# A change to a kernel

A Trainium2 kernel in raw Bass. Each change is traced through the code before it is run; then its result is given, and at the end why.

## The inputs

From the reference program:

~~~python
kernel_name = 'mk_sandwich_d1_jaxref_r4_6f48b5'
~~~

The reference program's inputs, by name, type and shape:

~~~text
L0_attn_x: float32 [4, 1024, 256]
L0_attn_w1: float32 [256, 256]
L0_attn_w2: float32 [256, 256]
L0_attn_w3: float32 [256, 256]
L0_attn_conv_w: float32 [256, 1, 3]
L0_attn_conv_b: float32 [256]
L0_attn_A_w: float32 [512, 256]
L0_attn_A_b: float32 [512]
L0_attn_B_w: float32 [512, 256]
L0_attn_B_b: float32 [512]
L0_attn_C_w: float32 [256, 512]
L0_attn_C_b: float32 [256]
L0_attn_D_w: float32 [256, 256]
L0_attn_D_b: float32 [256]
L0_attn_dl_w: float32 [512, 256]
L0_attn_dl_b: float32 [512]
L0_ffn_ln_gamma: float32 [256]
L0_ffn_ln_beta: float32 [256]
L0_ffn_router_w: float32 [256, 8]
L0_ffn_gate_up_w: float32 [8, 256, 2048]
L0_ffn_down_w: float32 [8, 1024, 256]
L0_ffn_shared_gate_up_w: float32 [256, 512]
L0_ffn_shared_down_w: float32 [256, 256]
~~~

## The kernel

This version passes the check below. Parts that the changes do not touch are left out, as marked.

~~~python
import concourse.bass as bass
from concourse import mybir
from contextlib import ExitStack
F32 = mybir.dt.float32
F32R = mybir.dt.float32r
I32 = mybir.dt.int32
ALU = mybir.AluOpType
ACT = mybir.ActivationFunctionType
AX = mybir.AxisListType
P = 128
B, L, D, H = 4, 1024, 256, 512
E, F, FS, K = 8, 1024, 256, 2
T = B * L
DC, HC, FC, SC = D // P, H // P, F // P, FS // P
HALF = 512
HT = HALF // P
LT = L // P
TT = T // P
EPS = 1e-5
CLIP = 10.0
LINEAR = 16.0
DL_AT, A_AT, B_AT = 0, DC * H, DC * 2 * H
C_AT = DC * 3 * H
DD_AT = C_AT + HC * D
W_COLS = DD_AT + DC * D
W1_AT, W2_AT, W3_AT = 0, DC * D, 2 * DC * D
RT_AT = 3 * DC * D
F_COLS = RT_AT + DC * E
SGU_AT, SDN_AT = 0, DC * 2 * FS
S_COLS = SDN_AT + SC * D
V_CW, V_CB = 0, 3 * DC
V_AB = V_CB + DC
V_BB, V_DLB = V_AB + HC, V_AB + 2 * HC
V_CDB = V_DLB + HC
V_G, V_BE = V_CDB + 2 * DC, V_CDB + 3 * DC
V_COLS = V_BE + DC
G = 256
GT = G // P
NG = (T * K + E * (G - 1)) // G
CW = 4 * P + D
MAXG = T // G + 1
CAP = T + G
ROW = D + 4
ID, CODE, SECOND, MORE = D, D + 1, D + 2, D + 3
SPARE = E * CAP
WB = E * FC // B
WS = 3
X_AT, H_AT, D_AT, R_AT = 16, 0, 16, 16
GUW = 2 * 4 * P
XS = 5
def mixer(nc, x, w_e, w_s, weights, full, consts, shared, xs_dram, x1_dram, acc_dram, fill, vec, ident,
          tok_id, pad, zeros, neg_half, tables, group_expert, group_change, group_row, group_code, out):
    with ExitStack() as ctx:
        def sb(name, shape, dt=F32):
            return ctx.enter_context(nc.sbuf_tensor(name, shape, dt))
        def sem(name):
            return ctx.enter_context(nc.semaphore(name))
        w_both = sb("w_both", [P, 2 * W_COLS + HALF // 8], F32R)
        xs_hi = sb("xs_hi", [P, DC, L], F32R)
        xs_lo = sb("xs_lo", [P, DC, L], F32R)
        h_hi = [sb(f"h_hi{i}", [P, HC, HALF], F32R) for i in range(2)]
        h_lo = [sb(f"h_lo{i}", [P, HC, HALF], F32R) for i in range(2)]
        x_in = sb("x_in", [P, LT, D])
        u = sb("u", [P, DC, L + 2])
# ... lines 65 to 102 left out
        both_flat = sb("both", [P, E * LT])
# ... lines 104 to 106 left out
        before = sb("before", [P, P])
# ... lines 108 to 112 left out
        ones = sb("ones", [P, HALF])
        w_hi, w_lo = w_both[:, 0:W_COLS], w_both[:, W_COLS:2 * W_COLS]
        start_row, limits, group_no, number = tables
        star = sb("star", [P, 3], I32)
# ... lines 117 to 125 left out
        banks = [ctx.enter_context(nc.psum_tensor(f"bank{i}", [P, HALF], F32)) for i in range(8)]
# ... lines 127 to 154 left out
        carried_a, carried_h = sem("carried_a"), sem("carried_h")
        h_hi_ready, h_lo_ready = sem("h_hi_ready"), sem("h_lo_ready")
        s_done, s_ready = sem("s_done"), sem("s_ready")
        g_done, g_ready, z_ready = sem("g_done"), sem("g_ready"), sem("z_ready")
# ... lines 159 to 169 left out
        def free(engine, what):
            if what == "x_ps":
                engine.wait_ge(yn_ready, 2 * B + 1)
            elif what == "gu_ps":
                engine.wait_ge(s_hid, 4 * B)
            elif what == "down_ps":
                engine.wait_ge(s_out, 4 * B)
                engine.wait_ge(slots_ready, B + 2)
            elif what == "xg":
                engine.wait_ge(s_done, 4 * B + 2)
                engine.wait_ge(cv_ready, 4 * B + 2)
            elif what == "gate":
                engine.wait_ge(xs_lo_ready, 4 * B)
                engine.wait_ge(plan_ready, 1)
            elif what == "x1":
                engine.wait_ge(x1_stored, 16 + 32 * B)
            elif what == "acc":
                engine.wait_ge(ends_cleared, 16 * (E + 2))
                for i in range(2):
                    for f in range(2):
                        engine.wait_ge(s_stored[i][f], 16 * sum(buf_of(k) == i for k in range(2 * B)))
        flat = lambda v: v.rearrange("p a b -> p (a b)")
        quad = lambda v: v.rearrange("p (a b c) -> p a b c", a=2, b=2)
        xs_flat = [flat(v[:, :, :]) for v in (xs_hi, xs_lo)]
        d_base = (FC - 2) * GUW + D_AT
        gu_ring = [w_both[:, f * GUW:(f + 1) * GUW] for f in range(FC - 2)] + [v[:, 0:GUW] for v in xs_flat]
        d_ring = [w_both[:, d_base + f * 2 * D:d_base + (f + 1) * 2 * D] for f in range(FC - 2)]
        d_ring += [v[:, GUW + D_AT:GUW + D_AT + 2 * D] for v in xs_flat]
        u_flat, cv_flat, x_flat = flat(u[:, :, :]), flat(cv[:, :, :]), flat(x_in[:, :, :])
        x_home = [flat(v[:, :, :])[:, X_AT:X_AT + 2 * DC * G] for v in h_hi]
        h_home = [flat(v[:, :, :])[:, H_AT:H_AT + 4 * G] for v in h_lo]
        by_tile = lambda v: v.rearrange("p (t d) -> p t d", d=D)
        acc = [by_tile(flat(xnt[:, k, :, :])) for k in range(XS)] + [by_tile(x_flat[:, k * TC * D:(k + 1) * TC * D]) for k in range(2)]
        acc += [by_tile(flat(s[:, :, :]))]
        x1 = [by_tile(flat(v[:, :, :])[:, k * TC * D:(k + 1) * TC * D]) for v in (e_raw, e_high) for k in range(2)]
        homes = (gu_ring, d_ring, quad(u_flat[:, R_AT:R_AT + 2 * GT * ROW]), quad(x_home[0]), quad(x_home[1]),
                 u_flat[:, R_AT + 2 * GT * ROW:R_AT + 2 * GT * ROW + DC * G].rearrange("p (c g) -> p c g", g=G),
                 cv_flat[:, 0:4 * G].rearrange("p (i g) -> p i g", g=G),
                 h_home[0].rearrange("p (i g) -> p i g", g=G), h_home[1].rearrange("p (i g) -> p i g", g=G),
                 quad(cv_flat[:, 4 * G:4 * G + 2 * GT * D]), acc, x1, flat(xr[:, :, :]))
        e_sync, e_gpsimd, e_tensor, e_scalar, e_vector = experts(
            nc, ctx, w_s, xs_dram, acc_dram, x1_dram, out, group_expert, group_change, group_row, group_code, vec, ident, neg_half,
            homes, banks, star, free)
        block = ctx.enter_context(nc.Block())
        raw_w = xnt[:, :, :, :].rearrange("p s c l -> p (s c l)")
        y_n = g[:, :, :].rearrange("p c l -> p (c l)").rearrange("p (t d) -> p t d", d=D)
        LINKS = 17 + 2 * K
        UNITS = [(half, j) for half in range(2) for j in range(HC)]
        NU = len(UNITS)
        xt = cv
        counts = banks[5][:, LT * E:(LT + 2) * E]
        hid = [t[:, :, :] for t in (h, delta)]
        sh = [[a_cum[:, :].rearrange("p (t d) -> p t d", d=D), bx[:, :].rearrange("p (t d) -> p t d", d=D)],
              [x_in[:, 0:2, :], x_in[:, 2:4, :]]]
        def round_of(b, half):
            return (b, 0, LT) if b < B - 1 else (b + half, half * HT, HT)
        def hid_of(k):
            return hid[0 if k < B - 1 else k % 2]
        def buf_of(k):
            return 0 if k < B - 1 else k % 2
        def sh_of(k):
            return sh[buf_of(k)]
        def used(k):
            return 16 * sum(buf_of(i) == buf_of(k) for i in range(k))
        ORDER = {
            "sync":
# ... lines 236 to 239 left out
                "n10/3 xr1/3 n11/3 rw/3 st1/3 n12/3 sh/3 n13/3 n14/3 n15/3 sh/4 sh/5 ww/3 sh/6",
            "tensor":
                "t0/0 t1/0 t2/0 t3/0 u0/0 u1/0 u2/0 u3/0 dl0/0 dl1/0 A0/0 A1/0 dl2/0 dl3/0 b0/0 A2/0 b1/0 A3/0 A4/0 dl4/0 dl5/0 "
                "b2/0 A5/0 dl6/0 b3/0 A6/0 dl7/0 b4/0 d0.0/0 d0.1/0 b5/0 A7/0 d0.2/0 d0.3/0 b6/0 b7/0 d0.4/0 d0.5/0 t0/1 t1/1 "
# ... lines 244 to 307 left out
        def run(name, stages):
            for word in ORDER[name].split():
                stage, b = word.split("/")
                kind = stage.rstrip("0123456789.")
                stages[kind](int(b), *(int(i) for i in stage[len(kind):].split(".") if i))
        def W(hi_lo, at, c, width, lo=0, n=P):
            return hi_lo[:, at + c * width + lo:at + c * width + lo + n]
        @block.sync
        def _(sp):
            rows_of_star, weights_of_star, other_groups = e_sync(sp)
            def load_x(b, half):
                sp.dma_start(x_in[:, half * HT:(half + 1) * HT, :], x[b, rows_of(half), :].rearrange("(t p) d -> p t d", p=P)
                             ).then_inc(x_loaded[half], 16)
            def passed(semaphore, value):
                sp.wait_ge(semaphore, value)
                sp.sem_inc(sp_seen, 1)
            def rows_of(half):
                return slice(half * HALF, (half + 1) * HALF)
            def load_xr(b, half):
                k = b * 2 + half
                passed(x1_stored, k * 16 + 16)
                passed(n2_ready, k + 1)
                sp.dma_start(xr[:, :, :], x[b, rows_of(half), :].rearrange("(t p) d -> p t d", p=P)).then_inc(xr_loaded, 16)
            def store_x1(b, half):
                passed(x1_ready, b * 2 + half + 1)
                sp.dma_start(x1_dram[b, rows_of(half), :].rearrange("(t p) d -> p t d", p=P), xr[:, :, :]).then_inc(x1_stored, 16)
            def store_shared(k):
                for f in range(2):
                    rows = slice(k * HALF + f * 2 * P, k * HALF + (f + 1) * 2 * P)
                    sp.wait_ge(s_out, 2 * k + f + 1)
                    sp.dma_start(acc_dram[rows, :].rearrange("(t p) d -> p t d", p=P), sh_of(k)[f]).then_inc(s_stored[buf_of(k)][f], 16)
            def load_raw(c):
                sp.dma_start(e_raw[:, c % WS, :], w_e[c // FC, c % FC, :, :]).then_inc(e_raw_loaded[c % WS], 16)
            def next_chunk(b, n):
                c = b * WB + n
                slot = c % WS
                ahead = c + WS - 1
                if ahead < B * WB:
                    if c > 0:
                        sp.wait_ge(e_stored[ahead % WS], ahead // WS * 32)
                    load_raw(ahead)
                sp.wait_ge(e_lo_made, b * WB + n + 1)
                to = w_s[b * 2 + n // FC, n % FC, :, :]
                sp.dma_start(to[:, 0:CW], e_high[:, slot, :]).then_inc(e_stored[slot], 16)
                sp.dma_start(to[:, CW:2 * CW], e_raw[:, slot, :]).then_inc(e_stored[slot], 16)
            def load_weights(to, at, src, chunks, loaded):
                sp.dma_start(to[:, at:at + chunks * src.shape[1]].rearrange("p (c n) -> p c n", c=chunks),
                             src.rearrange("(c p) n -> p c n", p=P)).then_inc(loaded, 16)
# ... lines 356 to 371 left out
            def spare_rows(b):
                sp.wait_ge(consts_made, 2)
                sp.dma_start(xs_dram[SPARE:SPARE + G, :].rearrange("(p m) d -> p (m d)", p=P), spare).then_inc(ends_cleared, 16)
                sp.wait_ge(start_made, 1)
                sp.dma_start(acc_dram[T:T + G, :].rearrange("(p m) d -> p (m d)", p=P), zeros[:, 0:GT * D]).then_inc(ends_cleared, 16)
            def next_x(b, half):
                passed(t1_done, (b - 1) * 4 + 2 * half + 2)
                load_x(b, half)
            def first_rows(b):
                sp.wait_ge(star_ready, 1)
                sp.wait_ge(cv_ready, 4 * B + 2)
                for half in range(2):
                    sp.wait_ge(scattered[half], (B - 1) * 16 * HT * K)
                rows_of_star(b)
                rows_of_star(b, 1)
            def first_weights(b):
                sp.wait_ge(s_done, 4 * B + 2)
                for i in range(WS):
                    sp.wait_ge(e_stored[i], 32 * ((B * WB - 1 - i) // WS + 1))
                weights_of_star()
# ... lines 392 to 404 left out
        def _(pe):
            first_turn, all_groups = e_tensor(pe)
            def product(out, hi, lo, x_hi, x_lo, first, last):
                nc.tensor.matmul(out, hi, x_hi, start=first, stop=False)
                nc.tensor.matmul(out, hi, x_lo, start=False, stop=False)
                return nc.tensor.matmul(out, lo, x_hi, start=False, stop=last)
            def full(out, w, x, first, last):
                return nc.tensor.matmul(out, w, x, start=first, stop=last)
# ... lines 413 to 424 left out
            def u_product(b, n):
                half, o = n // 2, n % 2
                cols = slice(half * HALF, (half + 1) * HALF)
                if b == 0 and n == 0:
                    pe.wait_ge(w_full_loaded[0], 16)
                pe.wait_ge(xt_ready, b * 4 + 2 * half + 2)
                for c in range(DC):
                    i = full(banks[n][:, :], W(w_full, W1_AT, c, D, o * P), xt[:, c, cols], c == 0, c == DC - 1)
                i.then_inc(u_done, 1)
            def unit_product(b, n, at, bank, done):
                half, j = UNITS[n]
                cols = slice(half * HALF, (half + 1) * HALF)
                if b == 0 and n == 0:
                    pe.wait_ge(w_lo_ready, at // (DC * H) + 1)
                for c in range(DC):
                    if n in (0, HC):
                        pe.wait_ge(xs_lo_ready, b * 4 + 2 * half + c + 1)
                    i = product(banks[bank][:, :], W(w_hi, at, c, H, j * P), W(w_lo, at, c, H, j * P),
                                xs_hi[:, c, cols], xs_lo[:, c, cols], c == 0, c == DC - 1)
                i.then_inc(done, 1)
            def dl_unit(b, n):
                if n == 0:
                    pe.wait_ge(u_copied, b * 4 + 4)
                if b > 0 and n < 2:
                    pe.wait_ge((s_clipped, s_hid)[n], 2 * b)
                pe.wait_ge(delta_ready, b * NU + n + 1)
                unit_product(b, n, DL_AT, n % 2, dl_done)
            def a_unit(b, n):
                if n == 0:
                    pe.wait_ge(u_copied, b * 4 + 4)
                if b > 0 and n < 2:
                    pe.wait_ge((s_clipped, s_hid)[n], 2 * b)
                pe.wait_ge(da_ready, b * NU + n + 1)
                unit_product(b, n, A_AT, 2 + n % 2, a_done)
            def b_unit(b, n):
                pe.wait_ge(bx_ready, b * NU + n + 2)
                if n == 0 and b > 0:
                    pe.wait_ge(s_out, 2 * b)
                unit_product(b, n, B_AT, 4, b_done)
            def d_stage(b, half, d):
# ... lines 465 to 508 left out
                if d in (7, 8):
                    c = d - 7
                    if c == 0:
                        pe.wait_ge(n2_ready, k + 2)
                        pe.wait_ge(slots_ready, b + 1 if b < B - 1 else b + half + 1)
                        if half == 1:
                            pe.wait_ge(xnt_ready, 2 * k)
# ... lines 516 to 532 left out
                if d == 11:
# ... lines 534 to 537 left out
                    nc.tensor.matmul(counts[:, 0:E], before[:, :], count[:, :], start=True, stop=True)
                    nc.tensor.matmul(counts[:, E:2 * E], ones[:, 0:P], count[:, :], start=True, stop=True).then_inc(counts_done, 1)
            def sh_gate(k, f):
                if f == 0:
# ... lines 542 to 552 left out
            def sh_down(k, f):
                pe.wait_ge(s_hid, 2 * k + 2)
                if k or f:
                    pe.wait_ge(s_out, 2 * k + f)
                for t in range(2):
                    toks = slice((2 * f + t) * P, (2 * f + t + 1) * P)
                    for c in range(SC):
                        i = full(banks[4][:, t * D:(t + 1) * D], hid_of(k)[:, c, toks], W(w_sh, SDN_AT, c, D, 0, D),
                                 c == 0, c == SC - 1)
                i.then_inc(sd_done, 1)
# ... lines 563 to 566 left out
        def _(act):
# ... lines 568 to 570 left out
            def take_table(wanted):
                if wanted == "exp_ln" and table[0] != wanted:
                    act.preload_act_table_set("natural_log_exp_and_others")
                table[0] = wanted
            def split_high(b, n):
                at, src, chunks = weights[n]
                cols = slice(at, at + chunks * src.shape[1])
                act.wait_ge(w_raw_loaded[n], 16)
                nc.scalar.activation(w_hi[:, cols], raw_w[:, cols], ACT.Copy).then_inc(w_hi_ready, 1)
            def normalise_x(b, half):
                act.wait_ge(rs_ready, 2 * b + half + 1)
                for t in range(half * HT, (half + 1) * HT):
                    i = nc.scalar.activation(x_in[:, t, :], x_in[:, t, :], ACT.Identity, bias=nm[:, t:t + 1],
                                             scale=rs[:, t:t + 1])
                i.then_inc(xn_ready, 1)
            def copy_xt(b, n):
                half, c = n // 2, n % 2
                if n == 0 and b > 0:
                    act.wait_ge(xs_lo_ready, b * 4)
                act.wait_ge(t1_done, b * 4 + n + 1)
                nc.scalar.activation(xt[:, c, half * HALF:(half + 1) * HALF], banks[n][:, :], ACT.Copy).then_inc(xt_ready, 1)
            def copy_u(b, n):
                half, o = n // 2, n % 2
                if n == 0:
                    act.wait_ge(cv_ready, b * 4 + 2)
                act.wait_ge(u_done, b * 4 + n + 1)
                nc.scalar.activation(u[:, o, 1 + half * HALF:1 + (half + 1) * HALF], banks[n][:, :], ACT.Copy).then_inc(u_copied, 1)
            def conv_middle(b, n):
                half, o = n // 2, n % 2
                if b == 0:
                    act.wait_ge(vec_loaded, 16)
                act.wait_ge(u_copied, b * 4 + 3 + o)
                nc.scalar.activation(cv[:, o, half * HALF:(half + 1) * HALF], u[:, o, 1 + half * HALF:1 + (half + 1) * HALF], ACT.Identity,
                                     bias=vec[:, V_CB + o:V_CB + o + 1],
                                     scale=vec[:, V_CW + 3 * o + 1:V_CW + 3 * o + 2]).then_inc(cv0_ready, 1)
            def silu_cv(b, n):
                cols = (slice(None), n % 2, slice(n // 2 * HALF, (n // 2 + 1) * HALF))
                take_table("silu")
                act.wait_ge(cv_ready, b * 4 + n + 3)
                nc.scalar.activation(cv[cols], cv[cols], ACT.Silu).then_inc(silu_ready, 1)
            def round_xs(b, n):
                cols = (slice(None), n % 2, slice(n // 2 * HALF, (n // 2 + 1) * HALF))
                act.wait_ge(silu_ready, b * 4 + n + 1)
                if b > 0:
                    act.wait_ge(s_done, 4 * b + 2)
                nc.scalar.activation(xs_hi[cols], cv[cols], ACT.Copy).then_inc(xs_hi_ready, 1)
            def below_unit(b, n):
                half, j = UNITS[n]
                if b == 0 and n == 0:
                    act.wait_ge(cdb_made, 1)
                act.wait_ge(dl_done, b * NU + n + 1)
                act.wait_ge(da_ready, b * NU + n + 1)
                nc.scalar.activation(delta[:, n % 2, :], banks[n % 2][:, :], ACT.Relu, bias=knee[:, j:j + 1],
                                     scale=-1.0).then_inc(below_ready, 1)
            def exp_unit(b, n):
                take_table("exp_ln")
                act.wait_ge(below_ready, b * NU + n + 1)
                nc.scalar.activation(delta[:, n % 2, :], delta[:, n % 2, :], ACT.Exp, bias=linear[:, 0:1],
                                     scale=-1.0).then_inc(exp_ready, 1)
            def ln_unit(b, n):
                take_table("exp_ln")
                act.wait_ge(exp_ready, b * NU + n + 1)
                nc.scalar.activation(delta[:, n % 2, :], delta[:, n % 2, :], ACT.Ln, bias=1.0).then_inc(ln_ready, 1)
            def decay_unit(b, n):
                take_table("exp_ln")
                act.wait_ge(da_ready, b * NU + n + 3)
                nc.scalar.activation(decay[:, n % 2, :], decay[:, n % 2, :], ACT.Exp, scale=-1.0).then_inc(abar_ready, 1)
            def round_h(b, n):
                half, j = UNITS[n]
                act.wait_ge(h_ready, b * NU + n + 1)
                nc.scalar.activation(h_hi[half][:, j, :], h[:, n % 2, :], ACT.Copy).then_inc(h_hi_ready, 1)
            def d_stage(b, half, d):
                k = b * 2 + half
                if d in (0, 1):
# ... lines 645 to 649 left out
                    act.wait_ge(s_done, 2 * k + o + 3)
                    nc.scalar.activation(s[:, o, :], banks[6 + o][:, :], ACT.Identity, bias=cdb[:, o:o + 1]).then_inc(s_ready, 1)
                if d in (2, 3):
                    o = d - 2
# ... lines 654 to 685 left out
            def w_stage(b, n):
                c = b * WB + n
                act.wait_ge(e_raw_loaded[c % WS], c // WS * 16 + 16)
                if c >= WS:
                    act.wait_ge(e_stored[c % WS], c // WS * 32)
                nc.scalar.activation(e_high[:, (b * WB + n) % WS, :].bitcast(F32R), e_raw[:, (b * WB + n) % WS, :], ACT.Copy).then_inc(e_hi_made, 1)
            def sh_silu(k, f):
                take_table("silu")
                act.wait_ge(s_clipped, 2 * k + f + 1)
                nc.scalar.activation(hid_of(k)[:, f, :], hid_of(k)[:, f, :], ACT.Silu).then_inc(s_silu, 1)
            def sh_copy(k, f):
                act.wait_ge(sd_done, 2 * k + f + 1)
                if used(k):
                    act.wait_ge(s_stored[buf_of(k)][f], used(k))
                nc.scalar.activation(sh_of(k)[f], banks[4][:, :].rearrange("p (t d) -> p t d", d=D), ACT.Copy).then_inc(s_out, 1)
            run("scalar", {"p": split_high, "N": normalise_x, "t": copy_xt, "u": copy_u, "c": conv_middle, "S": silu_cv, "r": round_xs,
                           "be": below_unit, "exp": exp_unit, "ln": ln_unit, "abar": decay_unit, "hi": round_h, "d": d_stage, "w": w_stage,
# ... lines 703 to 705 left out
        def _(dve):
# ... lines 707 to 719 left out
            def split_low(b, n):
                at, src, chunks = weights[n]
                cols = slice(at, at + chunks * src.shape[1])
                dve.wait_ge(w_hi_ready, n + 1)
                nc.vector.tensor_tensor(w_lo[:, cols], raw_w[:, cols], w_hi[:, cols], ALU.subtract).then_inc(w_lo_ready, 1)
            def bias_sum(b):
                dve.wait_ge(vec_loaded, 16)
                nc.vector.memset(linear[:, :], LINEAR)
                nc.vector.tensor_scalar(knee[:, :], vec[:, V_DLB:V_DLB + HC], -1.0, LINEAR, ALU.mult, ALU.add)
                nc.vector.tensor_tensor(cdb[:, :], vec[:, V_CDB:V_CDB + DC], vec[:, V_CDB + DC:V_CDB + 2 * DC],
                                        ALU.add).then_inc(cdb_made, 1)
            def x_moments(b, half):
                tiles = slice(half * HT, (half + 1) * HT)
                dve.wait_ge(x_loaded[half], b * 16 + 16)
                moments(lambda t: x_in[:, half * HT + t, :], st[:, tiles, :], mv[:, tiles, :], HT, x_order, b * 2 + half + 1,
                        a_aggr, b * 2 + half + 1, ve[:, tiles], 1.0, EPS, mv_ready)
# ... lines 736 to 747 left out
            def xs_remainder(b, n):
                cols = (slice(None), n % 2, slice(n // 2 * HALF, (n // 2 + 1) * HALF))
                dve.wait_ge(xs_hi_ready, b * 4 + n + 1)
                nc.vector.tensor_tensor(xs_lo[cols], cv[cols], xs_hi[cols], ALU.subtract).then_inc(xs_lo_ready, 1)
            def delta_unit(b, n):
                half, j = UNITS[n]
                dve.wait_ge(ln_ready, b * NU + n + 1)
                nc.vector.scalar_tensor_tensor(out=delta[:, n % 2, :], in0=banks[n % 2][:, :],
                                               scalar=vec[:, V_DLB + j:V_DLB + j + 1], in1=delta[:, n % 2, :],
                                               op0=ALU.add, op1=ALU.max).then_inc(delta_ready, 1)
            def da_unit(b, n):
                half, j = UNITS[n]
                dve.wait_ge(delta_ready, b * NU + n + 3)
                dve.wait_ge(a_done, b * NU + n + 1)
                if b * NU + n >= 2:
                    dve.wait_ge(acum_ready, b * NU + n - 1)
                nc.vector.scalar_tensor_tensor(out=decay[:, n % 2, :], in0=banks[2 + n % 2][:, :],
                                               scalar=vec[:, V_AB + j:V_AB + j + 1], in1=delta[:, n % 2, :],
                                               op0=ALU.add, op1=ALU.mult).then_inc(da_ready, 1)
            def acum_unit(b, n):
# ... lines 768 to 775 left out
                nc.vector.tensor_tensor_scan(a_cum[:, :], decay[:, n % 2, :], zeros[:, 0:HALF],
                                             1.0 if first else carry_a[:, j:j + 1], ALU.mult, ALU.add).then_inc(acum_ready, 1)
                if first:
                    dve.wait_ge(acum_ready, b * NU + n + 1)
                    nc.vector.tensor_copy(carry_a[:, j:j + 1], a_cum[:, HALF - 1:HALF]).then_inc(carried_a, 1)
            def bx_unit(b, n):
                half, j = UNITS[n]
                dve.wait_ge(acum_ready, b * NU + n + 1)
                dve.wait_ge(b_done, b * NU + n + 1)
                if b > 0 or n > 0:
                    dve.wait_ge(h_ready, b * NU + n)
                if n == 0 and b > 0:
                    dve.wait_ge(s_stored[0][1], 16 * b)
                nc.vector.scalar_tensor_tensor(out=bx[:, :], in0=banks[4][:, :],
                                               scalar=vec[:, V_BB + j:V_BB + j + 1], in1=a_cum[:, :],
                                               op0=ALU.add, op1=ALU.mult).then_inc(bx_ready, 1)
            def h_unit(b, n):
# ... lines 793 to 800 left out
                nc.vector.tensor_tensor_scan(h[:, n % 2, :], ones[:, 0:HALF], bx[:, :],
                                             0.0 if first else carry_h[:, j:j + 1], ALU.mult, ALU.add).then_inc(h_ready, 1)
                if first:
                    dve.wait_ge(h_ready, b * NU + n + 1)
# ... lines 805 to 828 left out
                def link(i, step):
                    i.then_inc(route_steps, 1)
                    dve.wait_ge(route_steps, r * LINKS + step + 2)
                def wide(v):
                    return v.unsqueeze(2).to_broadcast([P, n, E])
# ... lines 834 to 857 left out
                    def share(i, step):
                        i.then_inc(meta_done, 1)
                        dve.wait_ge(meta_done, r * 3 + step)
# ... lines 861 to 902 left out
            def w_stage(b, n):
                dve.wait_ge(e_hi_made, b * WB + n + 1)
                nc.vector.tensor_tensor(e_raw[:, (b * WB + n) % WS, :], e_raw[:, (b * WB + n) % WS, :], e_high[:, (b * WB + n) % WS, :],
                                        ALU.subtract).then_inc(e_lo_made, 1)
            def sh_clip(k, f):
                dve.wait_ge(sg_done, 2 * k + f + 1)
                if buf_of(k) == 0:
                    dve.wait_ge(h_lo_ready, min(k + 1, B) * NU + 2)
                else:
                    dve.wait_ge(da_ready, B * NU + 2)
                if k >= 1:
                    dve.wait_ge(sd_done, 2 * k if k < B else 2 * k - 2)
                nc.vector.tensor_scalar(hid_of(k)[:, f, :], banks[2 * f][:, :], CLIP, -CLIP,
                                        ALU.min, ALU.max).then_inc(s_clipped, 1)
            def sh_times(k, f):
                dve.wait_ge(s_silu, 2 * k + f + 1)
                dve.wait_ge(su_done, 2 * k + f + 1)
                nc.vector.tensor_tensor(hid_of(k)[:, f, :], banks[2 * f + 1][:, :], hid_of(k)[:, f, :],
                                        ALU.mult).then_inc(s_hid, 1)
            def fullest(b):
                def chosen(i, step):
                    i.then_inc(star_steps, 1)
                    dve.wait_ge(star_steps, step)
# ... lines 926 to 941 left out
            def planned(i):
                n[0] += 1
                i.then_inc(steps, 1)
                dve.wait_ge(steps, n[0])
# ... lines 946 to 981 left out
        def _(pool):
            all_groups = e_gpsimd(pool)
            def root(rs, var, nm, minus_mean, order, count, ready):
                nc.gpsimd.tensor_tensor(rs, var, neg_half[:, 0:rs.shape[1]], ALU.pow).then_inc(order, 1)
                pool.wait_ge(order, count)
                nc.gpsimd.tensor_tensor(nm, minus_mean, rs, ALU.mult).then_inc(ready, 1)
# ... lines 988 to 999 left out
            def x_root(b, half):
                tiles = slice(half * HT, (half + 1) * HT)
                pool.wait_ge(mv_ready, 2 * b + half + 1)
                root(rs[:, tiles], ve[:, tiles], nm[:, tiles], mv[:, tiles, 0], root_a, 2 * b + half + 1, rs_ready)
            def h_remainder(b, n):
                half, j = UNITS[n]
                pool.wait_ge(h_hi_ready, b * NU + n + 1)
                nc.gpsimd.tensor_tensor(h_lo[half][:, j, :], h[:, n % 2, :], h_hi[half][:, j, :],
                                        ALU.subtract).then_inc(h_lo_ready, 1)
            def d_stage(b, half, d):
# ... lines 1010 to 1016 left out
                if d >= 12:
# ... lines 1018 to 1021 left out
                    for m in range(K):
                        nc.gpsimd.indirect_dma_start(
                            out=xs_dram, out_offset=bass.IndirectOffsetOnAxis(ap=slot_now[:, half, t, m:m + 1], axis=0),
                            in_=n2[:, half, t, :], in_offset=None).then_inc(scattered[half], 16)
            nc.gpsimd.memset(ident[:, :], 0.0)
            nc.gpsimd.memset(before[:, :], 1.0).then_inc(before_set, 1)
            pool.wait_ge(before_set, 1)
            nc.gpsimd.affine_select(out=ident[:, :], in_=ident[:, :], compare_op=ALU.not_equal, fill=1.0,
                                    base=0, pattern=[[-1, P]], channel_multiplier=1).then_inc(consts_made, 1)
            nc.gpsimd.affine_select(out=before[:, :], in_=before[:, :], compare_op=ALU.is_gt, fill=0.0,
# ... lines 1032 to 1039 left out
TC = 4
NC = TT // TC
def token_rows(dram):
    return dram.rearrange("b l d -> (b l) d").rearrange("(c t p) d -> c p t d", t=TC, p=P)
def experts(nc, ctx, w_s, xs_dram, acc_dram, x1_dram, out, group_expert, group_change, group_row, group_code, vec, ident, neg_half,
            homes, banks, star, free):
    def sb(name, shape, dt=F32):
        return ctx.enter_context(nc.sbuf_tensor(name, shape, dt))
    def sem(name):
        return ctx.enter_context(nc.semaphore(name))
    LAG = 3
    w_gu, w_d, rows, xg_hi, xg_lo, xg_f, gate, hg_hi, hg_lo, y, acc, x1, small = homes
    gu_hi, gu_lo = [part[:, 0:4 * P] for part in w_gu], [part[:, 4 * P:8 * P] for part in w_gu]
    d_hi, d_lo = [part[:, 0:D] for part in w_d], [part[:, D:2 * D] for part in w_d]
    ids = sb("ids", [P, 2, GT], I32)
    part = sb("part", [P, GT])
    share = sb("share", [P, 2, GT])
    meta_steps, meta_ready, seen = sem("meta_steps"), sem("meta_ready"), sem("waits_seen")
    cells = NC * TC
    st = small[:, 0:6 * cells].rearrange("p (c t k) -> p c t k", c=NC, k=6)
    mv = small[:, 6 * cells:8 * cells].rearrange("p (c t k) -> p c t k", c=NC, k=2)
    ve, rs, nm = [small[:, (8 + i) * cells:(9 + i) * cells].rearrange("p (c t) -> p c t", c=NC) for i in range(3)]
    acc_loaded = [sem(f"f_loaded{c}") for c in range(NC)]
    order, aggregated, moments = sem("f_order"), sem("f_aggregated"), sem("f_moments")
    rooted, rs_ready, normed = sem("f_rooted"), sem("f_rs_ready"), sem("f_normed")
    x1_moved, out_added = sem("x1_moved"), sem("out_added")
    sum_ready, sum_stored = sem("sum_ready"), sem("sum_stored")
    gu_ps, down_ps, x_ps = banks[0:2], [banks[2:4], banks[4:6]], banks[6]
    loaded = [sem(f"chunk_loaded{f}") for f in range(FC)]
    rows_loaded = [sem(f"x_rows_loaded{i}") for i in range(2)]
    x_turned, x_hi_ready, x_f_ready, x_lo_ready = sem("x_turned"), sem("x_hi_ready"), sem("x_f_ready"), sem("x_lo_ready")
    gu_done, down_done = sem("e_gu_done"), sem("e_down_done")
    clipped, silu_ready, h_ready = sem("e_clipped"), sem("e_silu"), sem("e_h_ready")
    h_hi_ready, h_lo_ready, y_ready = sem("e_h_hi"), sem("e_h_lo"), sem("e_y_ready")
    y_added = [sem(f"y_added{i}") for i in range(2)]
    def groups(eng, turn):
        turn(0, 0)
        with eng.Fori(0, (NG - 1) // 2) as i:
            for k in range(2):
                turn(i * 2 + 1 + k, 1 - k)
    assert NG % 2 == 1
    def sync(sp):
        def load_rows(g, par):
            row = sp.value_load(group_row[0:1, bass.ds(g, 1)], min_val=0, max_val=SPARE)
            sp.dma_start(rows[:, par, :, :], xs_dram[bass.ds(row, G), :].rearrange("(t p) d -> p t d", p=P)
                         ).then_inc(rows_loaded[par], 16)
        halves = lambda v: v.bitcast(F32).rearrange("p (h c) -> p h c", h=2)
        def chunk_parts(e, f):
            split = w_s[e, f, :, :].rearrange("p (h c) -> p h c", h=2)
            return split[:, :, 0:4 * P], split[:, :, 4 * P:CW]
        def load_chunk(g, f, e, new):
            sp.wait_ge(down_done, g * FC + f + 1)
            gu, d = chunk_parts(e, f)
            sp.dma_start(halves(w_gu[f]), gu, cond=new).then_inc(loaded[f], 16)
            sp.dma_start(halves(w_d[f]), d, cond=new).then_inc(loaded[f], 16)
        def turn(g, par):
            e = sp.value_load(group_expert[0:1, bass.ds(g, 1)], min_val=0, max_val=E - 1)
            new = sp.value_load(group_change[0:1, bass.ds(g, 1)], min_val=0, max_val=1)
            for f in range(FC):
                load_chunk(g, f, e, new)
                if f == 1:
                    if not (isinstance(g, int) and g == 0):
                        sp.wait_ge(x_turned, g * DC + DC)
                        sp.wait_ge(meta_ready, g)
                    load_rows(g + 1, 1 - par)
        def first_rows(b, par=0):
            row = sp.value_load(star[0:1, 1 + par:2 + par], min_val=0, max_val=SPARE)
            sp.dma_start(rows[:, par, :, :], xs_dram[bass.ds(row, G), :].rearrange("(t p) d -> p t d", p=P)
                         ).then_inc(rows_loaded[par], 16)
        def first_weights():
            e = sp.value_load(star[0:1, 0:1], min_val=0, max_val=E - 1)
            for f in range(FC):
                gu, d = chunk_parts(e, f)
                sp.dma_start(halves(w_gu[f]), gu).then_inc(loaded[f], 16)
                sp.dma_start(halves(w_d[f]), d).then_inc(loaded[f], 16)
        def others():
            def move_x1(c):
                if c % 2 == 0:
                    sp.dma_start(token_rows(out)[c, :, :, :], token_rows(x1_dram)[c, :, :, :]).then_inc(x1_moved, 16)
                else:
                    sp.dma_start(x1[c // 2], token_rows(x1_dram)[c, :, :, :]).then_inc(x1_moved, 16)
            sp.wait_ge(x_turned, 2 * DC)
            sp.wait_ge(meta_ready, 1)
            load_rows(2, 0)
# ... lines 1124 to 1144 left out
    def gpsimd(pool):
        def add_y(g, par):
            pool.wait_ge(y_ready, g + 3)
            if not (isinstance(g, int) and g == 0):
                pool.wait_ge(y_added[1 - par], (g_half(g, par) + par) * 16 * GT)
            pool.sem_inc(seen, 1)
            for t in range(GT):
                nc.gpsimd.indirect_dma_start(
                    out=acc_dram, out_offset=bass.IndirectOffsetOnAxis(ap=ids[:, par, t:t + 1], axis=0),
                    in_=y[:, par, t, :], in_offset=None, compute_op=ALU.add).then_inc(y_added[par], 16)
        def rest():
            free(pool, "acc")
            groups(pool, add_y)
            def root(c):
                pool.wait_ge(moments, c + 1)
                nc.gpsimd.tensor_tensor(rs[:, c, :], ve[:, c, :], neg_half[:, 0:TC], ALU.pow).then_inc(rooted, 1)
                pool.wait_ge(rooted, c + 1)
                nc.gpsimd.tensor_tensor(nm[:, c, :], mv[:, c, :, 0], rs[:, c, :], ALU.mult).then_inc(rs_ready, 1)
            def add_out(c):
                if c == 0:
                    pool.wait_ge(x1_moved, 16 * NC)
                pool.wait_ge(normed, c + 1)
                nc.gpsimd.dma_start(token_rows(out)[c, :, :, :], acc[c], accum_op=ALU.add).then_inc(out_added, 16)
            root(0)
            root(1)
            for c in range(2, NC):
                root(c)
                if c % 2 == 0:
                    add_out(c - 2)
            add_out(NC - 2)
        return rest
    def tensor(pe):
        def turn_rows(g, par, c):
            if c == 0:
                pe.wait_ge(rows_loaded[par], (g_half(g, par)) * 16 + 16)
                if isinstance(g, int) and g == 0:
                    free(pe, "x_ps")
            pe.wait_ge(x_f_ready, g * DC + c + 1)
            for t in range(GT):
                i = nc.tensor.transpose(x_ps[:, t * P:(t + 1) * P], rows[:, par, t, c * P:(c + 1) * P], ident[:, :])
            i.then_inc(x_turned, 1)
        def gate_up(g, par, f):
            pe.wait_ge(loaded[f], 32 if isinstance(g, int) and g == 0 else g * 32)
            if f == 0:
                pe.wait_ge(x_lo_ready, g * DC + DC)
            pe.wait_ge(h_ready, g * FC + f + 1)
            for m, at in enumerate((0, 2 * P)):
                out = gu_ps[f % 2][:, m * G:(m + 1) * G]
                for c in range(DC):
                    cols = slice(at + c * P, at + (c + 1) * P)
                    nc.tensor.matmul(out, gu_hi[f][:, cols], xg_hi[:, par, c, :], start=c == 0, stop=False)
                    nc.tensor.matmul(out, gu_hi[f][:, cols], xg_lo[:, par, c, :], start=False, stop=False)
                    i = nc.tensor.matmul(out, gu_lo[f][:, cols], xg_hi[:, par, c, :], start=False, stop=c == DC - 1)
            i.then_inc(gu_done, 1)
        def down(g, par, f):
            pe.wait_ge(h_lo_ready, g * FC + f + 1)
            if f == 0:
                pe.wait_ge(y_ready, g + 1)
            for t in range(GT):
                toks = slice(t * P, (t + 1) * P)
                out = down_ps[par][t][:, 0:D]
                nc.tensor.matmul(out, hg_hi[:, f % 4, toks], d_hi[f], start=f == 0, stop=False)
                nc.tensor.matmul(out, hg_hi[:, f % 4, toks], d_lo[f], start=False, stop=False)
                i = nc.tensor.matmul(out, hg_lo[:, f % 4, toks], d_hi[f], start=False, stop=f == FC - 1)
            i.then_inc(down_done, 1)
        def turn(g, par):
            for f in range(FC):
                gate_up(g, par, f)
                if f >= LAG:
                    down(g, par, f - LAG)
                elif not (isinstance(g, int) and g == 0):
                    down(g - 1, 1 - par, FC + f - LAG)
                if f in (1, 4):
                    turn_rows(g + 1, 1 - par, (f - 1) // 3)
        def first_turn(b, c):
            turn_rows(0, 0, c)
        def rest():
            free(pe, "gu_ps")
            turn(0, 0)
            free(pe, "down_ps")
            with pe.Fori(0, (NG - 1) // 2) as i:
                for k in range(2):
                    turn(i * 2 + 1 + k, 1 - k)
            for f in range(FC - LAG, FC):
                down(NG - 1, (NG - 1) % 2, f)
        return first_turn, rest
    def scalar(act):
        def rows_hi(g, par, c):
            act.wait_ge(x_turned, g * DC + c + 1)
            nc.scalar.activation(xg_hi[:, par, c, :], x_ps[:, 0:G], ACT.Identity,
                                 bias=vec[:, V_BE + c:V_BE + c + 1],
                                 scale=vec[:, V_G + c:V_G + c + 1]).then_inc(x_hi_ready, 1)
            nc.scalar.activation(xg_f[:, c, :], x_ps[:, 0:G], ACT.Identity,
                                 bias=vec[:, V_BE + c:V_BE + c + 1],
                                 scale=vec[:, V_G + c:V_G + c + 1]).then_inc(x_f_ready, 1)
        def h_high(g, f):
            act.wait_ge(h_ready, g * FC + f + 1 + 2)
            nc.scalar.activation(hg_hi[:, f % 4, :], gate[:, f % 4, :], ACT.Copy).then_inc(h_hi_ready, 1)
        def turn(g, par):
            for f in range(FC):
                if f >= 1:
                    h_high(g, f - 1)
                elif not (isinstance(g, int) and g == 0):
                    h_high(g - 1, FC - 1)
                act.wait_ge(clipped, g * FC + f + 1)
                nc.scalar.activation(gate[:, f % 4, :], gate[:, f % 4, :], ACT.Silu).then_inc(silu_ready, 1)
                if f in (2, 5):
                    rows_hi(g + 1, 1 - par, (f - 2) // 3)
        def first_hi(b, c):
            if c == 0:
                free(act, "xg")
            rows_hi(0, 0, c)
        def rest():
            act.sem_inc(down_done, FC)
            groups(act, turn)
            h_high(NG - 1, FC - 1)
            for c in range(NC):
                act.wait_ge(rs_ready, c + 1)
                for t in range(TC):
                    i = nc.scalar.activation(acc[c][:, t, :], acc[c][:, t, :], ACT.Identity, bias=nm[:, c, t:t + 1],
                                             scale=rs[:, c, t:t + 1])
                i.then_inc(normed, 1)
        return first_hi, rest
    def vector(dve):
        def rows_lo(g, par, c):
            dve.wait_ge(x_f_ready, g * DC + c + 2)
            nc.vector.tensor_tensor(xg_lo[:, par, c, :], xg_f[:, c, :], xg_hi[:, par, c, :],
                                    ALU.subtract).then_inc(x_lo_ready, 1)
        def copy_y(g, par):
            dve.wait_ge(down_done, (g + 1) * FC + FC)
            for t in range(GT):
                i = nc.vector.tensor_scalar(y[:, par, t, :], down_ps[par][t][:, 0:D], share[:, par, t:t + 1], None, ALU.mult)
            i.then_inc(y_ready, 1)
        def weigh(g, par):
            meta = lambda at: rows[:, par, :, at:at + 1].rearrange("p t k -> p (t k)")
            dve.wait_ge(rows_loaded[par], g_half(g, par) * 16 + 16)
            if not (isinstance(g, int) and g < 2):
                dve.wait_ge(y_added[par], g_half(g, par) * 16 * GT)
            nc.vector.scalar_tensor_tensor(out=part[:, :], in0=meta(CODE), scalar=group_code[:, bass.ds(g, 1)],
                                           in1=meta(MORE), op0=ALU.is_equal, op1=ALU.mult).then_inc(meta_steps, 1)
            nc.vector.tensor_copy(ids[:, par, :], meta(ID).bitcast(I32))
            dve.wait_ge(meta_steps, g + 1)
            nc.vector.tensor_tensor(share[:, par, :], part[:, :], meta(SECOND), ALU.add).then_inc(meta_ready, 1)
        def h_low(g, f):
            dve.wait_ge(h_hi_ready, g * FC + f + 1)
            nc.vector.tensor_tensor(hg_lo[:, f % 4, :], gate[:, f % 4, :], hg_hi[:, f % 4, :],
                                    ALU.subtract).then_inc(h_lo_ready, 1)
        def turn(g, par):
            for f in range(FC):
                dve.wait_ge(gu_done, g * FC + f + 1)
                nc.vector.tensor_scalar(gate[:, f % 4, :], gu_ps[f % 2][:, 0:G], CLIP, -CLIP,
                                        ALU.min, ALU.max).then_inc(clipped, 1)
                if f >= 1:
                    h_low(g, f - 1)
                elif not (isinstance(g, int) and g == 0):
                    h_low(g - 1, FC - 1)
                dve.wait_ge(silu_ready, g * FC + f + 1)
                nc.vector.tensor_tensor(gate[:, f % 4, :], gu_ps[f % 2][:, G:2 * G], gate[:, f % 4, :],
                                        ALU.mult).then_inc(h_ready, 1)
                if f == 2:
                    weigh(g, par)
                if f == LAG and not (isinstance(g, int) and g == 0):
                    copy_y(g - 1, 1 - par)
                if f in (3, 6):
                    rows_lo(g + 1, 1 - par, (f - 3) // 3)
        def seeds():
            dve.sem_inc(x_f_ready, 1)
            dve.sem_inc(h_ready, 2)
            dve.sem_inc(y_ready, 2)
        def first_lo(b, c):
            rows_lo(0, 0, c)
        def rest():
            free(dve, "gate")
            groups(dve, turn)
            h_low(NG - 1, FC - 1)
            copy_y(NG - 1, 0)
            def moments_of(c):
                dve.wait_ge(acc_loaded[c], 16)
                for t in range(TC):
                    i = nc.vector.bn_stats(st[:, c, t, :], acc[c][:, t, :])
                i.then_inc(order, 1)
                dve.wait_ge(order, c + 1)
                dve.sem_inc(seen, 1)
                for t in range(TC):
                    i = nc.vector.bn_aggr(mv[:, c, t, :], st[:, c, t, :])
                i.then_inc(aggregated, 1)
                dve.wait_ge(aggregated, c + 1)
                nc.vector.tensor_scalar(mv[:, c, :, 0], mv[:, c, :, 0], -1.0, None, ALU.mult)
                nc.vector.tensor_scalar(ve[:, c, :], mv[:, c, :, 1], 1.0, EPS, ALU.mult, ALU.add).then_inc(moments, 1)
            def add_x1(c):
                if c == 1:
                    dve.wait_ge(x1_moved, 16 * NC)
                dve.wait_ge(normed, c + 1)
                nc.vector.tensor_tensor(acc[c], acc[c], x1[c // 2], ALU.add).then_inc(sum_ready, 1)
            for c in range(NC):
                moments_of(c)
                if c % 2 == 1 and c > 1:
                    add_x1(c - 2)
            add_x1(NC - 1)
        return seeds, first_lo, rest
    return sync, gpsimd, tensor, scalar, vector
def g_half(g, par):
    if isinstance(g, int):
        return g // 2
    return (g - par) // 2
def program(nc, d, out):
    scratch = lambda name, shape: nc.dram_tensor(name, shape, F32, kind="Internal").ap()
# ... lines 1352 to 1355 left out
    with ExitStack() as ctx:
        def sb(name, shape, dt=F32):
            return ctx.enter_context(nc.sbuf_tensor(name, shape, dt))
# ... lines 1359 to 1367 left out
        fill = sb("fill", [P, E])
        ident = sb("ident", [P, P])
        neg_half = sb("neg_half", [P, LT])
        mixer(nc, d["x"], d["w_e"], w_s,
# ... lines 1372 to 1374 left out
              d["vecs"], [(SGU_AT, d["sgu"], DC), (SDN_AT, d["sdn"], SC)], xs_dram, x1_dram, acc_dram,
              fill, vec, ident, tok_id, pad, zeros, neg_half, tables,
              group_expert, group_change, group_row, group_code, out)
def kernel(**inputs):
# ... lines 1379 to 1393 left out
    d = {k: nc.dram_tensor(k, v.shape, mybir.dt.from_np(v.dtype), kind="ExternalInput").ap() for k, v in arrays.items()}
    out = nc.dram_tensor("out", (B, L, D), F32, kind="ExternalOutput").ap()
# ... lines 1396 to 1398 left out
~~~

## The check

Each version is built for the chip and then run in the instruction-level simulator with its race detector on. The run must end, and the outputs must be finite and agree with the reference within bounds. A version can fail by a data race, a semaphore race, a deadlock, NaN or inf, wrong values, a read of memory that it has not written, or a refusal by the build. The simulator fills memory that was never written with NaN and refuses most reads of bytes that still belong to an earlier tile. The race detector takes semaphore waits and drains, with what follows from them, as order. Queue order serves between TensorE's matmuls and transposes, except in the row-tile case below; on another engine it does not order a compute instruction's write after an earlier compute instruction's read, whatever the distance. It also counts as data races, when nothing orders them, two engines on one PSUM bank and 32-partition quadrant, reads included; two matmuls from different row tiles of one tiling mode into one bank and quadrant; and two Pool instructions in which different Q7 cores both read or both write the same 16 partitions, the cores being counted from each operand's start partition. A wait on an engine's compute instruction covers its earlier compute instructions. Most reads of SBUF or PSUM bytes last written under another tensor's name are refused, padding included.

## Change 1, to the kernel above

~~~diff
--- before.py
+++ after.py
@@ -45,7 +45,7 @@
 SPARE = E * CAP
 WB = E * FC // B
 WS = 3
-X_AT, H_AT, D_AT, R_AT = 16, 0, 16, 16
+X_AT, D_AT, H_AT, R_AT = 48, 48, (0, 0, 0, 0, 0, 0, 0, 16), 0
 GUW = 2 * 4 * P
 XS = 5
 def mixer(nc, x, w_e, w_s, weights, full, consts, shared, xs_dram, x1_dram, acc_dram, fill, vec, ident,
@@ -194,10 +194,11 @@
         d_base = (FC - 2) * GUW + D_AT
         gu_ring = [w_both[:, f * GUW:(f + 1) * GUW] for f in range(FC - 2)] + [v[:, 0:GUW] for v in xs_flat]
         d_ring = [w_both[:, d_base + f * 2 * D:d_base + (f + 1) * 2 * D] for f in range(FC - 2)]
-        d_ring += [v[:, GUW + D_AT:GUW + D_AT + 2 * D] for v in xs_flat]
+        d_ring += [v[:, GUW + at:GUW + at + 2 * D] for v, at in zip(xs_flat, (D_AT, 0))]
         u_flat, cv_flat, x_flat = flat(u[:, :, :]), flat(cv[:, :, :]), flat(x_in[:, :, :])
         x_home = [flat(v[:, :, :])[:, X_AT:X_AT + 2 * DC * G] for v in h_hi]
-        h_home = [flat(v[:, :, :])[:, H_AT:H_AT + 4 * G] for v in h_lo]
+        h_from = [f % 4 * (G + HALF // 8) + H_AT[f] for f in range(FC)]
+        h_home = [[flat(v[:, :, :])[:, at:at + G] for at in h_from] for v in h_lo]
         by_tile = lambda v: v.rearrange("p (t d) -> p t d", d=D)
         acc = [by_tile(flat(xnt[:, k, :, :])) for k in range(XS)] + [by_tile(x_flat[:, k * TC * D:(k + 1) * TC * D]) for k in range(2)]
         acc += [by_tile(flat(s[:, :, :]))]
@@ -205,7 +206,7 @@
         homes = (gu_ring, d_ring, quad(u_flat[:, R_AT:R_AT + 2 * GT * ROW]), quad(x_home[0]), quad(x_home[1]),
                  u_flat[:, R_AT + 2 * GT * ROW:R_AT + 2 * GT * ROW + DC * G].rearrange("p (c g) -> p c g", g=G),
                  cv_flat[:, 0:4 * G].rearrange("p (i g) -> p i g", g=G),
-                 h_home[0].rearrange("p (i g) -> p i g", g=G), h_home[1].rearrange("p (i g) -> p i g", g=G),
+                 h_home[0], h_home[1],
                  quad(cv_flat[:, 4 * G:4 * G + 2 * GT * D]), acc, x1, flat(xr[:, :, :]))
         e_sync, e_gpsimd, e_tensor, e_scalar, e_vector = experts(
             nc, ctx, w_s, xs_dram, acc_dram, x1_dram, out, group_expert, group_change, group_row, group_code, vec, ident, neg_half,
@@ -1064,7 +1065,8 @@
     rooted, rs_ready, normed = sem("f_rooted"), sem("f_rs_ready"), sem("f_normed")
     x1_moved, out_added = sem("x1_moved"), sem("out_added")
     sum_ready, sum_stored = sem("sum_ready"), sem("sum_stored")
-    gu_ps, down_ps, x_ps = banks[0:2], [banks[2:4], banks[4:6]], banks[6]
+    gu_ps, down_ps = banks[0:2], [banks[2:4], banks[4:6]]
+    x_ps = [banks[6][:, c * G:(c + 1) * G] for c in range(DC)]
     loaded = [sem(f"chunk_loaded{f}") for f in range(FC)]
     rows_loaded = [sem(f"x_rows_loaded{i}") for i in range(2)]
     x_turned, x_hi_ready, x_f_ready, x_lo_ready = sem("x_turned"), sem("x_hi_ready"), sem("x_f_ready"), sem("x_lo_ready")
@@ -1179,9 +1181,9 @@
                 pe.wait_ge(rows_loaded[par], (g_half(g, par)) * 16 + 16)
                 if isinstance(g, int) and g == 0:
                     free(pe, "x_ps")
-            pe.wait_ge(x_f_ready, g * DC + c + 1)
+            pe.wait_ge(x_f_ready, c + 1 if isinstance(g, int) and g == 0 else g * DC + 1)
             for t in range(GT):
-                i = nc.tensor.transpose(x_ps[:, t * P:(t + 1) * P], rows[:, par, t, c * P:(c + 1) * P], ident[:, :])
+                i = nc.tensor.transpose(x_ps[c][:, t * P:(t + 1) * P], rows[:, par, t, c * P:(c + 1) * P], ident[:, :])
             i.then_inc(x_turned, 1)
         def gate_up(g, par, f):
             pe.wait_ge(loaded[f], 32 if isinstance(g, int) and g == 0 else g * 32)
@@ -1203,9 +1205,9 @@
             for t in range(GT):
                 toks = slice(t * P, (t + 1) * P)
                 out = down_ps[par][t][:, 0:D]
-                nc.tensor.matmul(out, hg_hi[:, f % 4, toks], d_hi[f], start=f == 0, stop=False)
-                nc.tensor.matmul(out, hg_hi[:, f % 4, toks], d_lo[f], start=False, stop=False)
-                i = nc.tensor.matmul(out, hg_lo[:, f % 4, toks], d_hi[f], start=False, stop=f == FC - 1)
+                nc.tensor.matmul(out, hg_hi[f][:, toks], d_hi[f], start=f == 0, stop=False)
+                nc.tensor.matmul(out, hg_hi[f][:, toks], d_lo[f], start=False, stop=False)
+                i = nc.tensor.matmul(out, hg_lo[f][:, toks], d_hi[f], start=False, stop=f == FC - 1)
             i.then_inc(down_done, 1)
         def turn(g, par):
             for f in range(FC):
@@ -1214,8 +1216,9 @@
                     down(g, par, f - LAG)
                 elif not (isinstance(g, int) and g == 0):
                     down(g - 1, 1 - par, FC + f - LAG)
-                if f in (1, 4):
-                    turn_rows(g + 1, 1 - par, (f - 1) // 3)
+                if f == 1:
+                    for c in range(DC):
+                        turn_rows(g + 1, 1 - par, c)
         def first_turn(b, c):
             turn_rows(0, 0, c)
         def rest():
@@ -1230,16 +1233,16 @@
         return first_turn, rest
     def scalar(act):
         def rows_hi(g, par, c):
-            act.wait_ge(x_turned, g * DC + c + 1)
-            nc.scalar.activation(xg_hi[:, par, c, :], x_ps[:, 0:G], ACT.Identity,
+            act.wait_ge(x_turned, c + 1 if isinstance(g, int) and g == 0 else g * DC + DC)
+            nc.scalar.activation(xg_hi[:, par, c, :], x_ps[c], ACT.Identity,
                                  bias=vec[:, V_BE + c:V_BE + c + 1],
                                  scale=vec[:, V_G + c:V_G + c + 1]).then_inc(x_hi_ready, 1)
-            nc.scalar.activation(xg_f[:, c, :], x_ps[:, 0:G], ACT.Identity,
+            nc.scalar.activation(xg_f[:, c, :], x_ps[c], ACT.Identity,
                                  bias=vec[:, V_BE + c:V_BE + c + 1],
                                  scale=vec[:, V_G + c:V_G + c + 1]).then_inc(x_f_ready, 1)
         def h_high(g, f):
             act.wait_ge(h_ready, g * FC + f + 1 + 2)
-            nc.scalar.activation(hg_hi[:, f % 4, :], gate[:, f % 4, :], ACT.Copy).then_inc(h_hi_ready, 1)
+            nc.scalar.activation(hg_hi[f], gate[:, f % 4, :], ACT.Copy).then_inc(h_hi_ready, 1)
         def turn(g, par):
             for f in range(FC):
                 if f >= 1:
@@ -1287,7 +1290,7 @@
             nc.vector.tensor_tensor(share[:, par, :], part[:, :], meta(SECOND), ALU.add).then_inc(meta_ready, 1)
         def h_low(g, f):
             dve.wait_ge(h_hi_ready, g * FC + f + 1)
-            nc.vector.tensor_tensor(hg_lo[:, f % 4, :], gate[:, f % 4, :], hg_hi[:, f % 4, :],
+            nc.vector.tensor_tensor(hg_lo[f], gate[:, f % 4, :], hg_hi[f],
                                     ALU.subtract).then_inc(h_lo_ready, 1)
         def turn(g, par):
             for f in range(FC):
~~~

### Trace

1. The hunks, in order.
   - Constants: X_AT 16→48, D_AT 16→48, H_AT 0→an eight-entry tuple, R_AT 16→0. These place views inside `h_hi`, `w_both`, `xs_hi`/`xs_lo`, `h_lo` and `u`.
   - `d_ring`: the two `xs_flat` entries start at GUW+48 and GUW+0.
   - `h_home`: becomes two lists of eight [P, G] views of `h_lo`, passed directly in `homes`.
   - `x_ps`: becomes two 256-column views of bank 6.
   - `turn_rows`: new `x_f_ready` threshold and a per-`c` destination.
   - `down`: indexes `hg_hi[f]` and `hg_lo[f]`.
   - PE `turn`: both transposed halves are issued at f == 1.
   - `rows_hi`: new `x_turned` threshold and a per-`c` source.
   - `h_high`, `h_low`: list indexing.

2. Do the moved views fit? W_COLS = 4096+512 = 4608, so `w_both` has 9216+64 = 9280 columns. `d_base` = 6144+48 = 6192, and six chunks of 512 end at 9264. `xs_flat` has 2048 columns; the D parts are 1072:1584 in `xs_hi` and 1024:1536 in `xs_lo`, both clear of the gate/up part 0:1024. `x_home` is 48:1072 of 2048. `rows` is 0:1040 of `u` (2052 columns), and `xg_f` is 1040:1552. No view leaves its tensor or overlaps a neighbour.

3. The list for h. `f % 4 * (G + HALF // 8)` has stride 320. Starts for f = 0..7 are 0, 320, 640, 960, 0, 320, 640, 976, and the last view ends at 1232 of 2048. Chunk 7 (976:1232) overlaps chunk 3 (960:1216) and nothing else. Each view is [P, 256] F32R, so `[:, toks]` is a 128-column stationary operand as before. Every old `[:, f % 4, ...]` of hg is replaced: three matmuls in `down`, one write in `h_high`, and one read and one write in `h_low`. `down` is called with 0..4 and with FC+f-LAG = 5, 6, 7, all valid indices.

4. Can chunk 7 overwrite chunk 3 before `down` has read it? `down(g, 3)` is issued in PE turn g at f = 6, ahead of `gate_up(g, 7)`. `h_high(g, 7)` waits `h_ready` at g*FC+10, which after the seed of 2 is DVE's product of chunk 7, itself behind `gu_done` g*FC+8. That wait covers the earlier PE reads. `h_low(g, 7)` waits `h_hi_ready` behind it. Going back, `h_high(g+1, 3)` sits behind `gu_done` of (g+1, 3), while `down(g, 7)` was issued at f = 2 of that turn. Chunk 7 is wholly rewritten before its own read, so the 16-column shift leaves no stale column in a read.

5. Do the new columns 1024:1232 of `h_lo` meet mixer reads? `h_lo[half][:, j, :]` with j = 2 is read by PE for the C products. The first `h_high` needs `h_ready` 3, which needs `gu_done` 1 from the PE instruction after `free(pe, "gu_ps")`, so the mixer's earlier PE reads are covered. Pool's writes there precede those PE reads through `h_lo_ready`. PE's mixer d_stage is partly left out; the printed lines show no other tenant of `h_lo`.

6. `h_hi` at 48:1072. Act's `free(act, "xg")` waits `s_done` 4*B+2. The last s wait in act's d_stage is 2*7+1+3 = 18 = 4*B+2, so all s products are finished, and with them the reads of `h_hi`. `xg_lo` is written by DVE after `x_f_ready`, which act raises after the same wait.

7. `u` from column 0. Column 0 of `u` was outside `rows` before and is padding for the convolution. Could the last convolution still read it? `first_rows` waits `cv_ready` 4*B+2, and `silu_cv` for b = 3, n = 3 waits 12+6 = 18, the same final count. The convolution of the last batch is therefore complete before the row DMA. conv_sides is left out, but its output is what this count signals. No later batch needs the zero again. Nothing reads columns 1552:1568, which `xg_f` has given up.

8. Weight chunks. `first_weights` waits `s_done` 4*B+2, covering PE reads of `w_both` and `xs`. The DMA fills exactly the 512 columns that `d_hi`/`d_lo` slice, since both derive from the same `w_d` entries. Offset 0 in `xs_lo` is therefore consistent between writer and reader.

9. Bank 6 is now written in both halves. The Trainium skill (PSUM) says collisions go by bank and quadrant, not by column, so the split alone protects nothing. Group 0: PE c = 0 waits `x_f_ready` 1 (seed); act waits `x_turned` 1, reads, and raises `x_f_ready` to 2; PE c = 1 waits 2 and writes; act waits `x_turned` 2. PE and act alternate strictly.

10. Group 1, issued in turn 0 at f = 1: both c wait `x_f_ready` 1*2+1 = 3, which is seed plus both group 0 copies. PE writes 0:256 and then 256:512. Act at f = 2 waits `x_turned` 1*2+2 = 4, so c = 1 is complete before act reads c = 0. At f = 5 it reads the upper half. Group 2 waits for 5, meaning both act copies of group 1 are finished. The same holds in the loop: group g waits 2g+1 and act waits 2g+2. Had act kept `g * DC + c + 1`, that wait by itself would not cover the second transpose; the changed line does.

11. Does the second transpose damage the first? A first-write flag clears bits, not data, and neither transpose accumulates onto the other. The c = 0 values survive until act reads them.

12. Could mixer data live in bank 6 columns 256:512 between the two first turns? `free(pe, "x_ps")` waits `yn_ready` 2*B+1. The ORDER words and PE's d_stage are partly left out, so later use of bank 6 cannot be read here. No printed line shows one.

13. Deadlock from taking c = 1 early? PE turn g at f = 1 needs `rows_loaded` of group g+1, the very wait that c = 0 already had there. `load_rows(g + 1)` needs `x_turned` 2g+2 (group g, from turn g-1), `meta_ready` g (weigh g-1), and `down_done` g*FC+2, which less the seed FC is down(g-1, 1), issued at turn g-1, f = 4. All lie behind PE. The `x_f_ready` value 2(g+1)+1 needs `rows_hi(g, c = 1)`, already demanded by `gate_up(g, 0)` through `x_lo_ready`. For `load_rows(2)`, `x_turned` 4 now comes earlier.

14. Reuse of `rows` and `xg`. The row DMA still waits for both halves of group g. Act's write of `xg_hi` for g+1 at f = 2 follows `clipped` of (g, 2), hence all `gate_up(g-1)` reads. DVE's `rows_lo(g)` reads of `xg_f` are behind the same wait. PE reads `rows` of g+1 only after `rows_loaded`.

15. Weighing. No printed access is left unordered, no view leaves its tensor, and no wait cycle forms. The riskiest new access is act's read of bank 6 for c = 0 beside PE's c = 1 write, covered from group 1 on by `g * DC + DC`. Remaining doubt is in unseen tenants of bank 6 and `h_lo`. The forecast is a pass.

Verdict before the run: it passes the check (chance of passing: 87 in 100).

### Result

The version passed the check. It also gave the right result on a Trainium2 chip.

## Why change 1 passed

A near version failed with a data race:

~~~text
PsumBankConflict: PSUM bank conflict (core 0): PE WRITE(bank6) and the earlier Activation READ(bank6) both use PSUM bank 6, partitions 0-31, and nothing orders them: the earlier instruction is Activation instruction #478 and engine PE is only synchronized with Activation instructions through #474.
Prior Instruction I-6247 : ACT Activation out=[dt.float32@u_set+1040:[[2052, 128], [1, 256]]] in=[dt.float32@bank6_set:[[512, 128], [1, 256]], dt.float32@vec_set+26:[[28, 128], [1, 1]], dt.float32@vec_set+24:[[28, 128], [1, 1]], 0] func=ActivationFunctionType.Identity  update:S[x_f_ready]++1
[cut]
~~~

From that version to this one:

~~~diff
--- before.py
+++ after.py
@@ -46,5 +46,5 @@
 WB = E * FC // B
 WS = 3
-X_AT, D_AT, H_AT, R_AT = 48, [48, 48, 48, 48, 48, 48, 48, 0], [0, 0, 0, 0, 0, 0, 0, 16], 0
+X_AT, D_AT, H_AT, R_AT = 48, 48, (0, 0, 0, 0, 0, 0, 0, 16), 0
 GUW = 2 * 4 * P
 XS = 5
@@ -192,7 +192,8 @@
         quad = lambda v: v.rearrange("p (a b c) -> p a b c", a=2, b=2)
         xs_flat = [flat(v[:, :, :]) for v in (xs_hi, xs_lo)]
+        d_base = (FC - 2) * GUW + D_AT
         gu_ring = [w_both[:, f * GUW:(f + 1) * GUW] for f in range(FC - 2)] + [v[:, 0:GUW] for v in xs_flat]
-        d_from = [(FC - 2) * GUW + f * 2 * D + D_AT[f] for f in range(FC - 2)] + [GUW + at for at in D_AT[FC - 2:]]
-        d_ring = [v[:, at:at + 2 * D] for v, at in zip([w_both] * (FC - 2) + xs_flat, d_from)]
+        d_ring = [w_both[:, d_base + f * 2 * D:d_base + (f + 1) * 2 * D] for f in range(FC - 2)]
+        d_ring += [v[:, GUW + at:GUW + at + 2 * D] for v, at in zip(xs_flat, (D_AT, 0))]
         u_flat, cv_flat, x_flat = flat(u[:, :, :]), flat(cv[:, :, :]), flat(x_in[:, :, :])
         x_home = [flat(v[:, :, :])[:, X_AT:X_AT + 2 * DC * G] for v in h_hi]
@@ -1181,5 +1182,5 @@
                 if isinstance(g, int) and g == 0:
                     free(pe, "x_ps")
-            pe.wait_ge(x_f_ready, g * DC + 1)
+            pe.wait_ge(x_f_ready, c + 1 if isinstance(g, int) and g == 0 else g * DC + 1)
             for t in range(GT):
                 i = nc.tensor.transpose(x_ps[c][:, t * P:(t + 1) * P], rows[:, par, t, c * P:(c + 1) * P], ident[:, :])
@@ -1233,5 +1234,5 @@
     def scalar(act):
         def rows_hi(g, par, c):
-            act.wait_ge(x_turned, g * DC + c + 1)
+            act.wait_ge(x_turned, c + 1 if isinstance(g, int) and g == 0 else g * DC + DC)
             nc.scalar.activation(xg_hi[:, par, c, :], x_ps[c], ACT.Identity,
                                  bias=vec[:, V_BE + c:V_BE + c + 1],
~~~

The easiest place to break is bank 6. The two transposes of a group now fill different halves, `x_ps[c]`, but still share one bank and its quadrants. A PE write and an ACT read there clash by bank and quadrant, whatever the columns, by the message and the Trainium skill's PSUM page.

For group 0, PE's second transpose waits `x_f_ready` 2. The seed gives 1, and ACT's `xg_f` copy of c = 0 gives the other. From group 1 on, both transposes are issued together. PE waits `g * DC + 1`, so every copy of the previous group is done. ACT waits `g * DC + DC`, so both transposes are done before it reads either half.

The near version had `g * DC + 1` for group 0 too, so c = 1 waited only for the seed. ACT waited `g * DC + c + 1`, so in group 0 its c = 0 read needed only the first transpose and could run beside the second.

The message shows ACT reading columns 0:256 of bank 6 into `u_set+1040`, the c = 0 `xg_f` copy, against a PE write. That write is the c = 1 transpose of the same group: the next group's transposes wait for every copy, and the two waits are the only lines of the diff that change what the program does. The group is not named, but only PE's wait could have allowed it: in group 0 ACT waits `c + 1` in both versions, and from group 1 on ACT's read of c = 0 is behind `clipped` of a chunk that PE multiplied after both transposes.

The kernel before the change alternated per half: PE waited `g * DC + c + 1` on `x_f_ready`, ACT the same on `x_turned`.

The trace in hindsight. The forecast was right. Steps 9 and 10 decided it: they treated the split halves as one bank, ran both new waits for groups 0, 1 and 2, and said that the old ACT threshold by itself would not cover the second transpose. The near version's message bears out that a read and the second transpose can clash. Steps 5, 6, 7 and 12 leaned on left-out lines: the mixer's use of `h_lo`, the s products in PE's d_stage, the convolution, and other users of bank 6. The pass settles these for the simulator, including the doubt about unseen tenants of bank 6 and `h_lo`. The chip run gave the right result.

To carry over. When a change splits one PSUM bank into column halves and issues both writes together, check that the reader waits for the last write and the next writer for the last read, and run the first group by hand where its issue pattern differs from the loop's.
